# A change to a kernel

A Trainium2 kernel in raw Bass. Each change is traced through the code before it is run; then its result is given, and at the end why.

## The inputs

The reference program's inputs, by name, type and shape:

~~~text
L0_attn_x: float32 [4, 512, 128]
L0_attn_w_q: float32 [128, 128]
L0_attn_w_k: float32 [128, 128]
L0_attn_w_v: float32 [128, 128]
L0_attn_w_o: float32 [128, 128]
L0_ffn_router_w: float32 [8, 128]
L0_ffn_router_b: float32 [8]
L0_ffn_expert_w: float32 [8, 128, 128]
L0_ffn_expert_b: float32 [8, 128]
L0_c: float32 [4, 128]
L0_wmod: float32 [128, 768]
~~~

## The kernel

This version passes the check below.

~~~python
from contextlib import ExitStack
import concourse.bass as bass
from concourse import mybir
F32 = mybir.dt.float32
BF16 = mybir.dt.bfloat16
ALU = mybir.AluOpType
ACT = mybir.ActivationFunctionType
AX_X = mybir.AxisListType.X
B, S, D = 4, 512, 128
H, HD, E = 16, 8, 8
P = 128
NT = S // P
G = 4
UB = H // G
NU = B * UB
TU = G * NT
TILES = NU * TU
PARTS = 3
ROWS = PARTS * PARTS * HD
PAD = 96
MROW = 96
SLOT = 2 * HD
EPS = 1e-5
SUMMED = 2
BANKS = ((0,), (1,), (2, 3))
TB = G * len(BANKS)
TILE_ORDER = (0, 2, 1, 3)
ST_LAG = 26
PV_LAG = ST_LAG + TU + 1
PV_STEPS = 11
def first_query(j):
    return P * min(j, SUMMED)
def place(j, q):
    return (S - P) * j + q
def bank_step(s):
    n, i = divmod(s, NT)
    return n * len(BANKS) + i if i < len(BANKS) and 0 <= n < NU * G else None
def schedule():
    at = {e: {} for e in ("pe", "act", "dve", "pool", "sp")}
    def put(step, batch, part, **stage):
        for engine, name in stage.items():
            for one in ([name] if isinstance(name, str) else name):
                at[engine].setdefault(step, []).append((one, batch, part))
    period = TILES // B
    for b in range(B):
        r = period * (b - 1) + 9 if b else -40
        put(r - 3, b, 0, dve="ln_stats")
        put(r - 2, b, 0, pool="ln_scale")
        put(r, b, 0, act="ln_apply")
        put(r + 3, b, 0, pe="x_turn")
        put(r + 4, b, 0, act="h_make")
        for n, p in enumerate((5, 7, 13, 15)):
            if b:
                put(r + p, b, n, pe="project")
                put(r + p + 1, b, n, dve="rotate")
            else:
                put(r + (5, 6, 8, 8)[n], b, n, pe="project_first", dve="rotate_first")
        cutter = "pool" if b else "dve"
        for x, o in ((0, 9), (1, 17)) if b else ((0, 7), (1, 8)):
            put(r + o, b, x, **{cutter: "rope_add"})
            put(r + o + 1, b, x, act="part_one")
            put(r + o + 2, b, x, **{cutter: "rest_one"})
            put(r + o + 3, b, x, act="part_two")
            put(r + o + 4, b, x, **{cutter: "part_three"})
            o = o + 7 if b else o + 1
            for n, name in enumerate(LOADS):
                put(r + o + 2 * n, b, x, **{"pool" if (b, x) == (0, 1) and n < 2 else "sp": name})
        v = r + 37 if b else r + 17
        put(v, b, 0, pe="project_v")
        put(v + 1, b, 0, act="v_make")
    put(-42, 0, 0, dve="silu")
    put(-41, 0, 0, dve="modulation")
    put(-38, 0, 0, pe="gate_make")
    put(-36, 0, 1, pe="gate_make")
    for g in range(2):
        put(-20, 0, g, dve="gate")
    for u in range(NU):
        s = TU * (u + 1)
        put(s, u, 0, pool="max_split")
        put(s + 4, u, 0, pe="max_turn")
        put(s + 4, u, 0, act="max_copy")
        put(s + 4, u, 0, sp="max_load")
    for b in range(B):
        e = period * b
        for w in range(2):
            o = e + TU + PV_LAG + PV_STEPS + 2 * TU * w
            put(o, b, w, act="o_copy")
            put(o + 2, b, w, pe="o_turn")
            put(o + 3, b, w, dve="o_norm")
        o += 4
        put(o, b, 0, pe="n_turn")
        put(o + 1, b, 0, act="n_copy")
        put(o + 2, b, 0, pe="out_project")
        put(o + 3, b, 0, dve="residual")
        put(o + 4, b, 1, dve="ln_stats")
        put(o + 5, b, 1, pool="ln_scale")
        put(o + 7, b, 1, act="ln_apply")
        put(o + 12, b, 1, pe="x_turn")
        put(o + 13, b, 1, act="h_make")
        put(o + 14, b, 0, pe="route")
        put(o + 15, b, 0, act="route_copy")
        put(o + 16, b, 0, pe="route_turn")
        put(o + 17, b, 0, dve="logits")
        put(o + 18, b, 0, act="route_exp")
        put(o + 19, b, 0, dve="choose")
        put(o + 22, b, 0, pe="choice_turn")
        put(o + 23, b, 0, act="choice_copy")
        o = e + 2 * period
        for x, p in enumerate((2, 6, 10, 18, 26, 28, 30, 32)):
            put(o + p, b, x, pe="spread")
            put(o + p + 1, b, x, dve="mask")
            if x == 0:
                put(o + p, b, 0, pe="bias")
            else:
                put(o + p, b, x - 1, pe="expert")
        put(o + p + 2, b, E - 1, pe="expert")
        put(o + p + 3, b, 0, dve="finish", sp="store")
    return at
FILLS = ("x_turn", "project", "project_v", "max_turn", "o_turn", "n_turn", "out_project", "route",
         "route_turn", "choice_turn", "spread")
CUTS = ("rope_add", "rest_one", "part_three")
LOADS = ("load_one", "load_two", "load_three")
def fill_numbers(pe_stages):
    n, order = {}, 0
    for step in sorted(pe_stages):
        for stage in pe_stages[step]:
            if stage[0] in FILLS:
                n[stage] = order
                order += 1
    return n
def numbers(stages, name):
    n = {}
    for step in sorted(stages):
        for stage in stages[step]:
            if stage[0] == name:
                n[stage[1:]] = len(n)
    return n
def reuse(act_stages, fill):
    read_by = {"ln_apply": "x_turn", "o_copy": "o_turn"}
    before, free = None, {}
    for step in sorted(act_stages):
        for stage in act_stages[step]:
            if stage[0] in read_by:
                if before:
                    free[stage] = fill[before] + 1
                before = (read_by[stage[0]], *stage[1:])
    return free
def adaln_block(nc, x, cT, wmod, w_qk, w_v, w_o, rope, ident, identb, kpad, w_route, b_route, ranks,
                w_experts, b_experts, out):
    at = schedule()
    fill = fill_numbers(at["pe"])
    ln_no = numbers(at["act"], "ln_apply")
    xn_free = reuse(at["act"], fill)
    first, last = min(min(v) for v in at.values()), max(max(v) for v in at.values())
    steps = range(first, last + 1)
    with ExitStack() as ctx:
        def sb(name, shape, dt=F32):
            return ctx.enter_context(nc.sbuf_tensor(name, shape, dt))
        def psum(name):
            return ctx.enter_context(nc.psum_tensor(name, [P, 512], F32))
        def sem(name):
            return ctx.enter_context(nc.semaphore(name))
        ident_s = sb("ident_s", [P, P])
        identb_s = sb("identb_s", [P, P], BF16)
        rope_s = sb("rope_s", [P, 4, S])
        wqk_s = sb("wqk_s", [P, 4, P])
        wv_s = sb("wv_s", [P, P])
        wog = sb("wog", [P, B, P])
        wr_s = sb("wr_s", [P, 32])
        br_s = sb("br_s", [P, E])
        ranks_s = sb("ranks_s", [P, E])
        we_s = sb("we_s", [P, E, P])
        be_s = sb("be_s", [P, NT * P])
        ones_w = sb("ones_w", [P, 2, 32])
        minus_half = sb("minus_half", [P, NT])
        c_s = sb("c_s", [P, B])
        c_e = sb("c_e", [P, B])
        silu = sb("silu", [P, B])
        modc = sb("modc", [P, 4, B])
        gate = sb("gate", [P, B * D])
        xs = sb("xs", [P, B, NT, D])
        stats = sb("stats", [P, NT, 6])
        mv = sb("mv", [P, NT, 2])
        lnw = sb("lnw", [P, 3, NT])
        xn = sb("xn", [P, NT, D])
        osum = xn[:, :, :].rearrange("p j d -> p (j d)")
        hT = sb("hT", [P, 2, S])
        rot = sb("rot", [P, 2, S])
        qk = sb("qk", [P, S])
        part = sb("part", [P, 2, PARTS, S], BF16)
        qrows = sb("qrows", [P, 2, H * S], BF16)
        krows = sb("krows", [P, 2, H * S], BF16)
        vals = sb("vals", [P, 2, NT, H, 32])
        negmax = sb("negmax", [P, 2, TU])
        mrest = sb("mrest", [P, TU])
        mparts = sb("mparts", [P, 2, PARTS, TU], BF16)
        mturned = sb("mturned", [PARTS * TU, 2, P], BF16)
        probs = sb("probs", [P, 2, G, place(NT - 1, S)])
        wmod_s = probs[:, 1, 0, 0:6 * D]
        wo_s = probs[:, 1, 1, 0:P]
        upper = sb("upper", [P, G, S])
        dsum = sb("dsum", [P, 2, 2, NT, 8])
        den = sb("den", [P, NT, 8])
        rden = sb("rden", [P, NT, 8])
        on = sb("on", [P, NT, 2, 8, HD])
        onT = sb("onT", [P, S])
        gate_a = onT
        lgT = sb("lgT", [P, P])
        choiceT = lgT
        lg = sb("lg", [P, 4, NT, E])
        rsmall = sb("rsmall", [P, 4, NT])
        choice = sb("choice", [P, NT, 32])
        choiceb = sb("choiceb", [P, NT, E], BF16)
        hm = sb("hm", [P, 2, S])
        s_ps = [psum(f"s_ps{i}") for i in range(3)]
        t_ps = [psum(f"t_ps{i}") for i in range(2)]
        o_ps, y_ps, side = psum("o_ps"), psum("y_ps"), psum("side")
        sideb = side[:, :].bitcast(BF16)
        first_banks = (s_ps[0], s_ps[1], s_ps[2], t_ps[1])
        side4 = side[:, :].rearrange("p (j c) -> p j c", j=NT)
        in_x = [sem(f"in_x{b}") for b in range(B)]
        in_c, in_mod, in_ident, in_qk, in_rope, in_v = (
            sem(n) for n in ("in_c", "in_mod", "in_ident", "in_qk", "in_rope", "in_v"))
        in_wo, in_pad, in_moe = sem("in_wo"), sem("in_pad"), sem("in_moe")
        rows_in = [[sem(f"{n}rows_in{i}") for i in range(2)] for n in "qk"]
        early_k_in = sem("early_k_in")
        max_in = [sem(f"max_in{i}") for i in range(2)]
        stored = sem("stored")
        c_exp, silu_done, mod_made, modc_done, gate_done = (
            sem(n) for n in ("c_exp", "silu_done", "mod_made", "modc_done", "gate_done"))
        fixed_set = sem("fixed_set")
        ln_stats_done, ln_scaled, xn_done = sem("ln_stats_done"), sem("ln_scaled"), sem("xn_done")
        side_full, side_read = sem("side_full"), sem("side_read")
        roped, one_done, rest_done, two_done, three_done = (
            sem(n) for n in ("roped", "one_done", "rest_done", "two_done", "three_done"))
        s_full, max_done, max_parts = (sem(n) for n in ("s_full", "max_done", "max_parts"))
        t_full, exp_done, masked, upper_used, pv_done = (
            sem(n) for n in ("t_full", "exp_done", "masked", "upper_used", "pv_done"))
        o_copied = sem("o_copied")
        lg_done, lg_exp, chosen, weighed = (sem(n) for n in ("lg_done", "lg_exp", "chosen", "weighed"))
        first_made = sem("first_made")
        summed, dsum_set = sem("summed"), sem("dsum_set")
        experts_done, y_read, y_done = sem("experts_done"), sem("y_read"), sem("y_done")
        dve_chain, pool_chain = sem("dve_chain"), sem("pool_chain")
        def sums_to(n):
            return n // NT * SUMMED + sum(j < SUMMED for j in TILE_ORDER[:n % NT + 1])
        def unit(n):
            return n // TU, n % TU // NT, TILE_ORDER[n % NT]
        def diagonal(u, g):
            a = probs[:, u % 2, g, 0:P]
            return bass.AP(a.tensor, a.offset, [a.ap[0], [place(1, P) - place(0, 0), NT], [1, P]])
        def load(queue, b, xq, i):
            rows = (qrows, krows)[xq]
            queue.wait_ge((one_done, two_done, three_done)[i], 2 * b + xq + 1)
            if b >= 2:
                queue.wait_ge(t_full, TB * UB * (b - 1))
            for j in range(PARTS):
                r = HD * (PARTS * i + j if xq == 0 else PARTS * j + i)
                queue.dma_start(rows[r:r + HD, b % 2, :], part[:, xq, i, :]).then_inc(
                    early_k_in if (b, xq) == (0, 1) and i < 2 else rows_in[xq][b % 2], 16)
        def loaded(b, x):
            n = 16 * PARTS * PARTS * (b // 2 + 1)
            if x == 0 or b % 2:
                return [(rows_in[x][b % 2], n)]
            early = 16 * PARTS * 2
            return [(rows_in[x][0], n - early), (early_k_in, early)]
        def cut_buffers(b, x):
            return (upper[:, 0:2, :], upper[:, 2, :]) if b == 0 and x == 1 else (rot, qk[:, :])
        def cut(engine, name, b, x):
            turned, whole = cut_buffers(b, x)
            if name == "rope_add":
                if b:
                    engine.wait_ge(side_read, fill["project", b, 2 * x + 1] + 1)
                if b:
                    engine.wait_ge(three_done, 2 * b + x)
                engine.tensor_tensor(whole, turned[:, 0, :], turned[:, 1, :], ALU.add).then_inc(roped, 1)
                engine.wait_ge(roped, 2 * b + x + 1)
            if name == "rest_one":
                engine.wait_ge(one_done, 2 * b + x + 1)
                engine.tensor_tensor(whole, whole, part[:, x, 0, :], ALU.subtract).then_inc(rest_done, 1)
                engine.wait_ge(rest_done, 2 * b + x + 1)
            if name == "part_three":
                engine.wait_ge(two_done, 2 * b + x + 1)
                engine.tensor_tensor(part[:, x, 2, :], whole, part[:, x, 1, :],
                                     ALU.subtract).then_inc(three_done, 1)
        block = ctx.enter_context(nc.Block())
        @block.sync
        def _(sp):
            def token_rows(a, b):
                return a[b].rearrange("(j p) d -> p j d", p=P)
            sp.dma_start(xs[:, 0], token_rows(x, 0)).then_inc(in_x[0], 16)
            sp.dma_start(ident_s[:, :], ident).then_inc(in_ident, 16)
            sp.dma_start(identb_s[:, :], identb).then_inc(in_ident, 16)
            sp.dma_start(wqk_s[:, :, :], w_qk).then_inc(in_qk, 16)
            sp.dma_start(rope_s[:, :, :], rope).then_inc(in_rope, 16)
            sp.dma_start(wv_s[:, :], w_v).then_inc(in_v, 16)
            for i in range(2):
                sp.dma_start(qrows[ROWS:PAD, i, :], kpad[0:PAD - ROWS, :]).then_inc(in_pad, 16)
                sp.dma_start(krows[ROWS:MROW + PARTS, i, :], kpad).then_inc(in_pad, 16)
            sp.dma_start(wo_s, w_o).then_inc(in_wo, 16)
            for b in range(1, B):
                sp.dma_start(xs[:, b], token_rows(x, b)).then_inc(in_x[b], 16)
            for dst, src in ((wr_s[:, :], w_route), (br_s[:, :], b_route), (ranks_s[:, :], ranks),
                             (we_s[:, :, :], w_experts), (be_s[:, :], b_experts)):
                sp.dma_start(dst, src).then_inc(in_moe, 16)
            for s in steps:
                for name, b, p in at["sp"].get(s, []):
                    if name in LOADS:
                        load(sp, b, p, LOADS.index(name))
                    if name == "max_load":
                        sp.wait_ge(side_read, fill["max_turn", b, 0] + 1)
                        h = G * (b % UB)
                        sp.dma_start(qrows[MROW:MROW + PARTS, b // UB % 2, h * S:(h + G) * S],
                                     mturned[:, b % 2, :]).then_inc(max_in[b % 2], 16)
                    if name == "store":
                        sp.wait_ge(y_done, b + 1)
                        sp.dma_start(token_rows(out, b), xs[:, b]).then_inc(stored, 16)
            sp.wait_ge(stored, 16 * B)
        @block.tensor
        def _(pe):
            pe.wait_ge(silu_done, 1)
            pe.wait_ge(in_mod, 16)
            for n, j in enumerate((0, 1, 3, 4)):
                mm = pe.matmul(t_ps[0][:, n * B:(n + 1) * B], wmod_s[:, j * D:(j + 1) * D], silu[:, :],
                               start=(n == 0), stop=True, skip_group_check=True)
            mm.then_inc(mod_made, 1)
            def begin(stage):
                if fill[stage]:
                    pe.wait_ge(side_read, fill[stage])
            def turn(src, stage):
                for j in range(NT):
                    mm = pe.transpose(side[:, j * P:(j + 1) * P], src(j), ident_s[:, :])
                mm.then_inc(side_full, 1)
            def side_stage(stage):
                name, b, p = stage
                if name in FILLS:
                    begin(stage)
                if name == "x_turn":
                    pe.wait_ge(in_ident, 32)
                    for j in range(NT):
                        pe.wait_ge(xn_done, NT * ln_no[b, p] + j + 1)
                        mm = pe.transpose(side[:, j * P:(j + 1) * P], xn[:, j, :], ident_s[:, :])
                    mm.then_inc(side_full, 1)
                if name == "gate_make":
                    bank, j = ((o_ps, 2), (y_ps, 5))[p]
                    for i in range(B):
                        mm = pe.matmul(bank[:, i * D:(i + 1) * D], silu[:, i:i + 1].broadcast_to((P, P)),
                                       wmod_s[:, j * D:(j + 1) * D], start=(i == 0), stop=True,
                                       skip_group_check=True)
                    mm.then_inc(mod_made, 1)
                if name == "project_first":
                    pe.wait_ge(in_qk, 16)
                    pe.wait_ge(side_read, fill["x_turn", b, 0] + 1)
                    pe.matmul(first_banks[p][:, :], wqk_s[:, p, :], hT[:, 0, :], start=True,
                              stop=True).then_inc(first_made, 1)
                if name == "project":
                    pe.wait_ge(in_qk, 16)
                    if p == 0:
                        pe.wait_ge(side_read, fill["x_turn", b, 0] + 1)
                    pe.matmul(side[:, :], wqk_s[:, p, :], hT[:, 0, :], start=True, stop=True).then_inc(side_full, 1)
                if name == "project_v":
                    pe.wait_ge(in_v, 16)
                    for j in range(NT):
                        mm = pe.matmul(side[:, j * P:(j + 1) * P], hT[:, 0, j * P:(j + 1) * P], wv_s[:, :],
                                       start=(j == 0), stop=True, skip_group_check=True)
                    mm.then_inc(side_full, 1)
                if name == "max_turn":
                    pe.wait_ge(max_parts, b + 1)
                    pe.transpose(sideb[0:PARTS * TU, 0:P], mparts[:, b % 2].rearrange("p a t -> p (a t)"),
                                 identb_s[:, :]).then_inc(side_full, 1)
                if name == "o_turn":
                    pe.wait_ge(o_copied, 2 * b + p + 1)
                    turn(lambda j: osum[:, j * P:(j + 1) * P], stage)
                if name == "n_turn":
                    pe.wait_ge(side_read, fill["o_turn", b, 1] + 1)
                    turn(lambda j: on[:, j].rearrange("p w g d -> p (w g d)"), stage)
                if name == "out_project":
                    pe.wait_ge(side_read, fill["n_turn", b, 0] + 1)
                    pe.wait_ge(gate_done, 1)
                    for j in range(NT):
                        mm = pe.matmul(side[:, j * P:(j + 1) * P], onT[:, j * P:(j + 1) * P], wog[:, b, :],
                                       start=(j == 0), stop=True, skip_group_check=True)
                    mm.then_inc(side_full, 1)
                if name == "route":
                    pe.wait_ge(side_read, fill["x_turn", b, 1] + 1)
                    pe.wait_ge(in_moe, 80)
                    for j in range(NT):
                        mm = pe.matmul(side[32 * j:32 * j + 32, 0:P], wr_s[:, :], hT[:, 1, j * P:(j + 1) * P],
                                       start=True, stop=True)
                    mm.then_inc(side_full, 1)
                if name == "route_turn":
                    pe.wait_ge(side_read, fill["route", b, 0] + 1)
                    pe.transpose(side[:, 0:P], lgT[:, :], ident_s[:, :]).then_inc(side_full, 1)
                if name == "choice_turn":
                    pe.wait_ge(chosen, 2 * b + 2)
                    pe.transpose(side[:, 0:P], choice[:, :, :].rearrange("p j e -> p (j e)"),
                                 ident_s[:, :]).then_inc(side_full, 1)
                if name == "bias":
                    pe.wait_ge(side_read, fill["choice_turn", b, 0] + 1)
                    pe.wait_ge(gate_done, 2)
                    if b:
                        pe.wait_ge(y_read, b)
                    pe.matmul(y_ps[:, :], choiceT[:, :], be_s[:, :], start=True, stop=False, skip_group_check=True)
                if name == "spread":
                    for j in range(NT):
                        mm = pe.matmul(side[:, j * P:(j + 1) * P], choiceb[:, j, p:p + 1].broadcast_to((P, P)),
                                       identb_s[:, :], start=(j == 0), stop=True, skip_group_check=True)
                    mm.then_inc(side_full, 1)
                if name == "expert":
                    pe.wait_ge(side_read, fill["spread", b, p] + 1)
                    for j in range(NT):
                        mm = pe.matmul(y_ps[:, j * P:(j + 1) * P], hm[:, p % 2, j * P:(j + 1) * P], we_s[:, p, :],
                                       start=False, stop=(p == E - 1), skip_group_check=True)
                    mm.then_inc(experts_done, 1)
            def score(n):
                u, g, j = unit(n)
                b, h = u // UB, G * (u % UB) + g
                if n % (TILES // B) == 0:
                    pe.wait_ge(in_pad, 64)
                    for xq in range(2):
                        for semaphore, value in loaded(b, xq):
                            pe.wait_ge(semaphore, value)
                if n >= 3:
                    if unit(n - 3)[2] < SUMMED:
                        pe.wait_ge(summed, sums_to(n - 3))
                    else:
                        pe.wait_ge(max_done, n - 2)
                pe.matmul(s_ps[n % 3][:, :], qrows[0:PAD, b % 2, h * S + j * P:h * S + (j + 1) * P],
                          krows[0:PAD, b % 2, h * S:(h + 1) * S], start=True, stop=True).then_inc(s_full, 1)
            def score_turned(n):
                u, g, k = n // TB, n % TB // len(BANKS), n % len(BANKS)
                b, h = u // UB, G * (u % UB) + g
                if n % TB == 0:
                    pe.wait_ge(max_in[u % 2], 16 * (u // 2 + 1))
                if n >= 2:
                    pe.wait_ge(exp_done, n - 1)
                at_col = 0
                for j in BANKS[k]:
                    q = first_query(j)
                    mm = pe.matmul(t_ps[n % 2][:, at_col:at_col + S - q],
                                   krows[0:MROW + PARTS, b % 2, h * S + j * P:h * S + (j + 1) * P],
                                   qrows[0:MROW + PARTS, b % 2, h * S + q:(h + 1) * S],
                                   start=(at_col == 0), stop=True, skip_group_check=True)
                    at_col += S - q
                mm.then_inc(t_full, 1)
            after = [j for j in range(NT) if j * P > first_query(j)]
            kinds = [("upper", 0)] + [("values", j) for j in range(NT)] + [("after", j) for j in after]
            products = {i * (PV_STEPS - 1) // (len(kinds) - 1): kind for i, kind in enumerate(kinds)}
            def value_step(n):
                u, i = n // TU, n % TU
                b, w, r = u // UB, u % UB // 2, u % 2
                if i == 0:
                    pe.wait_ge(masked, G * (u + 1))
                    pe.wait_ge(fixed_set, 1)
                    pe.wait_ge(gate_done, 1)
                    if r == 0 and u >= 2:
                        pe.wait_ge(o_copied, u // 2)
                    if u % UB == 0:
                        pe.wait_ge(side_read, fill["project_v", b, 0] + 1)
                kind, j = products.get(i, (None, 0))
                for g in range(G):
                    rows = slice(32 * g, 32 * g + 32)
                    if kind == "upper":
                        mm = pe.matmul(o_ps[rows, :], ones_w[:, r, :], upper[:, g, :], start=(r == 0), stop=False,
                                       skip_group_check=True)
                        if g == G - 1:
                            mm.then_inc(upper_used, 1)
                    if kind == "after":
                        q = first_query(j)
                        mm = pe.matmul(o_ps[rows, q:j * P], ones_w[:, r, :],
                                       probs[:, u % 2, g, place(j, q):place(j, j * P)],
                                       start=False, stop=False, skip_group_check=True)
                    if kind == "values":
                        mm = pe.matmul(o_ps[rows, j * P:S], vals[:, b % 2, j, 8 * r + 4 * w + g, :],
                                       probs[:, u % 2, g, place(j, j * P):place(j, S)],
                                       start=False, stop=(j == NT - 1), skip_group_check=True)
                if i == max(products):
                    mm.then_inc(pv_done, 1)
            for s in steps:
                if 0 <= s < TILES:
                    score(s)
                n = bank_step(s - ST_LAG)
                if n is not None:
                    score_turned(n)
                if 0 <= s - PV_LAG < TILES:
                    value_step(s - PV_LAG)
                for stage in at["pe"].get(s, []):
                    side_stage(stage)
        @block.scalar
        def _(act):
            act.dma_start(c_s[:, :], cT).then_inc(in_c, 16)
            act.dma_start(wmod_s, wmod).then_inc(in_mod, 16)
            act.wait_ge(in_c, 16)
            act.activation(c_e[:, :], c_s[:, :], ACT.Exp, scale=-1.0).then_inc(c_exp, 1)
            def side_stage(stage):
                name, b, p = stage
                if name == "ln_apply":
                    n = ln_no[b, p]
                    act.wait_ge(ln_scaled, n + 1)
                    if stage in xn_free:
                        act.wait_ge(side_full, xn_free[stage])
                    for j in range(NT):
                        act.activation(xn[:, j, :], xs[:, b, j, :], ACT.Identity, bias=lnw[:, 2, j:j + 1],
                                       scale=lnw[:, 1, j:j + 1]).then_inc(xn_done, 1)
                if name == "h_make":
                    act.wait_ge(modc_done, 1)
                    act.wait_ge(side_full, fill["x_turn", b, p] + 1)
                    act.activation(hT[:, p, :], side[:, :], ACT.Identity, bias=modc[:, 2 * p, b:b + 1],
                                   scale=modc[:, 2 * p + 1, b:b + 1]).then_inc(side_read, 1)
                if name == "part_one":
                    act.wait_ge(roped, 2 * b + p + 1)
                    if b:
                        for semaphore, value in loaded(b - 1, p):
                            act.wait_ge(semaphore, value)
                    act.copy(part[:, p, 0, :], cut_buffers(b, p)[1]).then_inc(one_done, 1)
                if name == "part_two":
                    act.wait_ge(rest_done, 2 * b + p + 1)
                    act.copy(part[:, p, 1, :], cut_buffers(b, p)[1]).then_inc(two_done, 1)
                if name == "v_make":
                    act.wait_ge(side_full, fill["project_v", b, 0] + 1)
                    act.wait_ge(fixed_set, 1)
                    if b >= 2:
                        act.wait_ge(pv_done, UB * (b - 1))
                    src = side[:, :].rearrange("p (j r h d) -> p j r h d", j=NT, r=2, h=8)
                    for r in range(2):
                        last_op = act.copy(vals[:, b % 2, :, 8 * r:8 * r + 8, SLOT * r:SLOT * r + HD], src[:, :, r])
                    last_op.then_inc(side_read, 1)
                if name == "max_copy":
                    act.wait_ge(side_full, fill["max_turn", b, 0] + 1)
                    if b >= 2:
                        act.wait_ge(max_in[b % 2], 16 * (b // 2))
                    act.copy(mturned[:, b % 2, :], sideb[0:PARTS * TU, 0:P]).then_inc(side_read, 1)
                if name == "o_copy":
                    act.wait_ge(pv_done, UB * b + 2 * p + 2)
                    act.wait_ge(side_full, xn_free[stage])
                    act.copy(osum, o_ps[:, :]).then_inc(o_copied, 1)
                if name == "n_copy":
                    act.wait_ge(side_full, fill["n_turn", b, 0] + 1)
                    act.copy(onT[:, :], side[:, :]).then_inc(side_read, 1)
                if name == "route_copy":
                    act.wait_ge(side_full, fill["route", b, 0] + 1)
                    act.copy(lgT[:, :], side[:, 0:P]).then_inc(side_read, 1)
                if name == "route_exp":
                    act.wait_ge(lg_done, b + 1)
                    act.activation(lg[:, 2], lg[:, 1], ACT.Exp).then_inc(lg_exp, 1)
                if name == "choice_copy":
                    act.wait_ge(side_full, fill["choice_turn", b, 0] + 1)
                    act.copy(choiceT[:, :], side[:, 0:P]).then_inc(side_read, 1)
            def sum_tile(n):
                u, g, j = unit(n)
                act.wait_ge(max_done, n + 1)
                if n == 0:
                    act.wait_ge(dsum_set, 1)
                if u >= 2 * UB and n % TU == 0:
                    act.wait_ge(side_read, fill["o_turn", u // UB - 2, 1] + 1)
                later = s_ps[n % 3][:, (j + 1) * P:S]
                act.activation(later, later, ACT.Exp, bias=negmax[:, u % 2, NT * g + j:NT * g + j + 1],
                               accum_out=dsum[:, u // UB % 2, u % UB // 2, j, 2 * g + u % 2:2 * g + u % 2 + 1]
                               ).then_inc(summed, 1)
            def exponentials(n):
                u, g, k = n // TB, n % TB // len(BANKS), n % len(BANKS)
                act.wait_ge(t_full, n + 1)
                if n == TB:
                    act.wait_ge(gate_done, 1)
                if n % TB == 0 and u >= 2:
                    act.wait_ge(pv_done, u - 1)
                j, tiles = BANKS[k][0], len(BANKS[k])
                width = S - first_query(j)
                a = probs[:, u % 2, g, place(j, first_query(j)):place(j, S)]
                dst = bass.AP(a.tensor, a.offset, [a.ap[0], [place(1, 0), tiles], [1, width]])
                src = t_ps[n % 2][:, 0:width * tiles].rearrange("p (j q) -> p j q", j=tiles)
                act.activation(dst, src, ACT.Exp).then_inc(exp_done, 1)
            for s in steps:
                n = s - 1
                if 0 <= n < TILES and unit(n)[2] < SUMMED:
                    sum_tile(n)
                for stage in at["act"].get(s, []):
                    side_stage(stage)
                n = bank_step(s - ST_LAG)
                if n is not None:
                    exponentials(n)
        @block.vector
        def _(dve):
            chain = [0]
            def link(ins):
                chain[0] += 1
                ins.then_inc(dve_chain, 1)
                dve.wait_ge(dve_chain, chain[0])
            def side_stage(stage):
                name, b, p = stage
                if name == "silu":
                    dve.wait_ge(c_exp, 1)
                    link(dve.tensor_scalar(c_e[:, :], c_e[:, :], 1.0, None, ALU.add))
                    link(dve.reciprocal(c_e[:, :], c_e[:, :]))
                    dve.tensor_tensor(silu[:, :], c_s[:, :], c_e[:, :], ALU.mult).then_inc(silu_done, 1)
                if name == "modulation":
                    dve.wait_ge(mod_made, 1)
                    for n, one in enumerate((0.0, 1.0, 0.0, 1.0)):
                        ins = dve.tensor_scalar(modc[:, n, :], t_ps[0][:, n * B:(n + 1) * B], one, None, ALU.add)
                    ins.then_inc(modc_done, 1)
                if name == "gate":
                    dve.wait_ge(mod_made, p + 2)
                    g, made = ((gate_a, o_ps), (gate, y_ps))[p]
                    link(dve.tensor_scalar(hm[:, p, :], made[:, :], 0.0, 2.0, ALU.is_ge, ALU.mult))
                    link(dve.tensor_scalar(hm[:, p, :], hm[:, p, :], 1.0, None, ALU.subtract))
                    link(dve.tensor_tensor(g[:, :], made[:, :], hm[:, p, :], ALU.mult))
                    ins = dve.scalar_tensor_tensor(g[:, :], g[:, :], 0.25, hm[:, p, :], ALU.max, ALU.mult)
                    if p == 0:
                        link(ins)
                        dve.wait_ge(in_wo, 16)
                        ins = dve.tensor_tensor(wog[:, :, :], gate_a[:, :].rearrange("p (b d) -> p b d", b=B),
                                                wo_s.unsqueeze(1).broadcast_to((P, B, P)), ALU.mult)
                    ins.then_inc(gate_done, 1)
                    dve.wait_ge(gate_done, p + 1)
                if name == "rotate_first":
                    dve.wait_ge(in_rope, 16)
                    dve.wait_ge(first_made, p + 1)
                    link(dve.tensor_tensor(cut_buffers(0, p // 2)[0][:, p % 2, :], first_banks[p][:, :], rope_s[:, p, :], ALU.mult))
                if name in CUTS:
                    cut(dve, name, b, p)
                if name == "ln_stats":
                    n = ln_no[b, p]
                    if p == 0:
                        dve.wait_ge(in_x[b], 16)
                    for j in range(NT):
                        ins = dve.bn_stats(stats[:, j, :], xs[:, b, j, :])
                    link(ins)
                    if n:
                        dve.wait_ge(ln_scaled, n)
                    for j in range(NT):
                        ins = dve.bn_aggr(mv[:, j, :], stats[:, j, :])
                    ins.then_inc(ln_stats_done, 1)
                    dve.wait_ge(ln_stats_done, n + 1)
                if name == "rotate":
                    dve.wait_ge(in_rope, 16)
                    dve.wait_ge(side_full, fill["project", b, p] + 1)
                    if 2 * b + p // 2:
                        dve.wait_ge(roped, 2 * b + p // 2)
                    dve.tensor_tensor(rot[:, p % 2, :], side[:, :], rope_s[:, p, :],
                                      ALU.mult).then_inc(side_read, 1)
                if name == "o_norm":
                    dve.wait_ge(summed, sums_to(TU * (UB * b + 2 * p + 2) - 1))
                    dve.wait_ge(side_full, fill["o_turn", b, p] + 1)
                    v = side[:, :].rearrange("p (j g c) -> p j g c", j=NT, g=8)
                    if b and p == 0:
                        dve.wait_ge(side_full, fill["n_turn", b - 1, 0] + 1)
                    link(dve.tensor_tensor(den[:, :, :], v[:, :, :, HD], dsum[:, b % 2, p], ALU.add))
                    link(dve.reciprocal(rden[:, :, :], den[:, :, :]))
                    dve.tensor_tensor(on[:, :, p], v[:, :, :, 0:HD],
                                      rden[:, :, :].unsqueeze(3).broadcast_to((P, NT, 8, HD)),
                                      ALU.mult).then_inc(side_read, 1)
                if name == "residual":
                    dve.wait_ge(side_full, fill["out_project", b, 0] + 1)
                    dve.tensor_tensor(xs[:, b], side4, xs[:, b], ALU.add).then_inc(side_read, 1)
                    dve.wait_ge(side_read, fill["out_project", b, 0] + 1)
                if name == "logits":
                    dve.wait_ge(side_full, fill["route_turn", b, 0] + 1)
                    if b:
                        dve.wait_ge(lg_exp, b)
                    turned = side[:, 0:P].rearrange("p (j e) -> p j e", j=NT)
                    dve.tensor_tensor(lg[:, 0], turned[:, :, 0:E], br_s[:, :].unsqueeze(1).broadcast_to((P, NT, E)),
                                      ALU.add).then_inc(side_read, 1)
                    dve.wait_ge(side_read, fill["route_turn", b, 0] + 1)
                    link(dve.tensor_reduce(rsmall[:, 0, :], lg[:, 0], AX_X, ALU.max))
                    dve.tensor_tensor(lg[:, 1], lg[:, 0], rsmall[:, 0, :].unsqueeze(2).broadcast_to((P, NT, E)),
                                      ALU.subtract).then_inc(lg_done, 1)
                if name == "choose":
                    dve.wait_ge(lg_done, b + 1)
                    link(dve.tensor_scalar(lg[:, 3], lg[:, 1], 0.0, None, ALU.is_ge))
                    link(dve.tensor_tensor(lg[:, 3], lg[:, 3], ranks_s[:, :].unsqueeze(1).broadcast_to((P, NT, E)),
                                           ALU.mult))
                    link(dve.tensor_reduce(rsmall[:, 1, :], lg[:, 3], AX_X, ALU.min))
                    if b:
                        dve.wait_ge(experts_done, E * b)
                    dve.tensor_tensor(choice[:, :, 0:E], lg[:, 3],
                                      rsmall[:, 1, :].unsqueeze(2).broadcast_to((P, NT, E)),
                                      ALU.is_equal).then_inc(chosen, 1)
                    dve.wait_ge(chosen, 2 * b + 1)
                    dve.tensor_copy(choiceb[:, :, :], choice[:, :, 0:E]).then_inc(chosen, 1)
                    dve.wait_ge(lg_exp, b + 1)
                    link(dve.tensor_reduce(rsmall[:, 2, :], lg[:, 2], AX_X, ALU.add))
                    link(dve.reciprocal(rsmall[:, 3, :], rsmall[:, 2, :]))
                if name == "mask":
                    dve.wait_ge(side_full, fill["spread", b, p] + 1)
                    if E * b + p >= 2:
                        dve.wait_ge(experts_done, E * b + p - 1)
                    dve.tensor_tensor(hm[:, p % 2, :], side[:, :], hT[:, 1, :], ALU.mult).then_inc(side_read, 1)
                if name == "finish":
                    dve.wait_ge(experts_done, E * (b + 1))
                    for j in range(NT):
                        ins = dve.scalar_tensor_tensor(hm[:, 0, j * P:(j + 1) * P], y_ps[:, j * P:(j + 1) * P],
                                                       rsmall[:, 3, j:j + 1], gate[:, b * D:(b + 1) * D],
                                                       ALU.mult, ALU.mult)
                    ins.then_inc(y_read, 1)
                    dve.wait_ge(y_read, b + 1)
                    dve.tensor_tensor(xs[:, b], hm[:, 0, :].rearrange("p (j d) -> p j d", j=NT), xs[:, b],
                                      ALU.add).then_inc(y_done, 1)
            def maximum(n):
                u, g, j = unit(n)
                i = NT * g + j
                dve.wait_ge(s_full, n + 1)
                if n % TU == 0 and u >= 2:
                    dve.wait_ge(max_parts, u - 1)
                dve.tensor_reduce(negmax[:, u % 2, i:i + 1], s_ps[n % 3][:, :], AX_X, ALU.max,
                                  negate=True).then_inc(max_done, 1)
            dve.memset(dsum[:, :, :, :, :], 0.0).then_inc(dsum_set, 1)
            link(dve.memset(choice[:, :, :], 0.0))
            for s in steps:
                for stage in at["dve"].get(s, []):
                    side_stage(stage)
                if 0 <= s < TILES:
                    maximum(s)
        @block.gpsimd
        def _(pool):
            chain = [0]
            def link(ins):
                chain[0] += 1
                ins.then_inc(pool_chain, 1)
                pool.wait_ge(pool_chain, chain[0])
            def fixed():
                link(pool.memset(minus_half[:, :], -0.5))
            def fixed_values():
                pool.memset(ones_w[:, :, :], 0.0)
                link(pool.memset(vals[:, :, :, :, :], 0.0))
                for r in range(2):
                    at_ones = slice(SLOT * r + HD, SLOT * r + 2 * HD)
                    pool.memset(ones_w[:, r, at_ones], 1.0)
                    for i in range(2):
                        ins = pool.memset(vals[:, i, :, 8 * r:8 * r + 8, at_ones], 1.0)
                ins.then_inc(fixed_set, 1)
            def side_stage(stage):
                name, b, p = stage
                if name == "ln_scale":
                    n = ln_no[b, p]
                    pool.wait_ge(ln_stats_done, n + 1)
                    if n:
                        pool.wait_ge(xn_done, NT * n)
                    link(pool.tensor_scalar(lnw[:, 0, :], mv[:, :, 1], EPS, 1.0, ALU.add, ALU.mult))
                    link(pool.tensor_tensor(lnw[:, 1, :], lnw[:, 0, :], minus_half[:, :], ALU.pow))
                    link(pool.tensor_tensor(lnw[:, 2, :], mv[:, :, 0], lnw[:, 1, :], ALU.mult))
                    pool.tensor_scalar(lnw[:, 2, :], lnw[:, 2, :], -1.0, 0.0, ALU.mult, ALU.add).then_inc(ln_scaled, 1)
                if name in CUTS:
                    cut(pool, name, b, p)
                if name in LOADS:
                    load(pool, b, p, LOADS.index(name))
                if name == "max_split":
                    m = mparts[:, b % 2]
                    pool.wait_ge(max_done, TU * (b + 1))
                    if b >= 2:
                        pool.wait_ge(side_full, fill["max_turn", b - 2, 0] + 1)
                    link(pool.tensor_scalar(m[:, 0, :], negmax[:, b % 2, :], 1.0, 0.0, ALU.mult, ALU.add))
                    link(pool.tensor_tensor(mrest[:, :], negmax[:, b % 2, :], m[:, 0, :], ALU.subtract))
                    link(pool.tensor_scalar(m[:, 1, :], mrest[:, :], 1.0, 0.0, ALU.mult, ALU.add))
                    pool.tensor_tensor(m[:, 2, :], mrest[:, :], m[:, 1, :], ALU.subtract).then_inc(max_parts, 1)
            def mask(u, g):
                pool.wait_ge(exp_done, TB * u + len(BANKS) * (g + 1))
                if u and g == 0:
                    pool.wait_ge(upper_used, u)
                d = diagonal(u, g)
                link(pool.affine_select(out=upper[:, g, :].rearrange("p (j q) -> p j q", j=NT), in_=d,
                                        compare_op=ALU.is_ge, fill=0.0, base=-1, pattern=[[0, NT], [-1, P]],
                                        channel_multiplier=1))
                pool.affine_select(out=d, in_=d, compare_op=ALU.is_ge, fill=0.0, base=0,
                                   pattern=[[0, NT], [1, P]], channel_multiplier=-1).then_inc(masked, 1)
            fixed()
            fixed_values()
            for s in steps:
                n = s - ST_LAG
                if 0 <= n < TILES and n % NT == NT - 1:
                    mask(n // TU, n % TU // NT)
                for stage in at["pool"].get(s, []):
                    side_stage(stage)
def kernel(L0_attn_x, L0_attn_w_q, L0_attn_w_k, L0_attn_w_v, L0_attn_w_o, L0_ffn_router_w, L0_ffn_router_b,
           L0_ffn_expert_w, L0_ffn_expert_b, L0_c, L0_wmod):
    import numpy as np
    import concourse.bacc as bacc
    from concourse.bass_utils import run_bass_kernel_spmd
    bf16 = mybir.dt.np(mybir.dt.bfloat16)
    def by_dim(w, swap):
        t = np.asarray(w).reshape(H, HD, D).transpose(2, 1, 0)
        return (t[:, [1, 0, 3, 2, 5, 4, 7, 6]] if swap else t).reshape(D, D)
    w_qk = np.stack([by_dim(L0_attn_w_q, 0), by_dim(L0_attn_w_q, 1), by_dim(L0_attn_w_k, 0),
                     by_dim(L0_attn_w_k, 1)], axis=1)
    w_v = np.asarray(L0_attn_w_v).reshape(2, 2, G, HD, D).transpose(4, 1, 0, 2, 3).reshape(D, D)
    w_o = np.asarray(L0_attn_w_o).T.reshape(2, 2, G, HD, D).transpose(0, 2, 1, 3, 4).reshape(D, D)
    w_route = np.zeros((D, 32), np.float32)
    w_route[:, :E] = np.asarray(L0_ffn_router_w).T
    b_experts = np.zeros((NT, 32, NT, D), np.float32)
    for j in range(NT):
        b_experts[j, :E, j] = np.asarray(L0_ffn_expert_b)
    half = np.arange(HD // 2, dtype=np.float32)
    freq = np.float32(10000.0) ** (-(half * np.float32(2.0) / np.float32(HD)))
    angle = (np.arange(S, dtype=np.float32)[:, None] * freq[None, :]).astype(np.float32)
    cos, sin = np.cos(angle).astype(np.float32), np.sin(angle).astype(np.float32)
    rope = np.zeros((HD, H, 4, S), np.float32)
    for d in range(HD):
        signed = sin[:, d // 2] if d % 2 else -sin[:, d // 2]
        for n, table in enumerate((cos[:, d // 2], signed)):
            rope[d, :, n] = table / np.sqrt(np.float32(HD))
            rope[d, :, 2 + n] = table
    kpad = np.zeros((MROW + PARTS - ROWS, H * S), bf16)
    kpad[MROW - ROWS:] = 1
    arrays = {
        "x": L0_attn_x, "cT": np.asarray(L0_c).T, "wmod": L0_wmod, "w_qk": w_qk, "w_v": w_v, "w_o": w_o,
        "rope": rope.reshape(P, 4, S), "ident": np.eye(P, dtype=np.float32), "identb": np.eye(P).astype(bf16),
        "kpad": kpad, "w_route": w_route,
        "b_route": np.broadcast_to(np.asarray(L0_ffn_router_b), (P, E)),
        "ranks": np.broadcast_to(np.arange(E, dtype=np.float32) - E, (P, E)),
        "w_experts": np.asarray(L0_ffn_expert_w).transpose(2, 0, 1),
        "b_experts": b_experts.reshape(P, NT * D),
    }
    nc = bacc.Bacc("TRN2", target_bir_lowering=False, num_devices=1)
    held, args = {}, []
    for name, a in arrays.items():
        a = np.ascontiguousarray(a)
        held[f"in_{name}"] = a
        args.append(nc.dram_tensor(f"in_{name}", a.shape, mybir.dt.from_np(a.dtype), kind="ExternalInput").ap())
    args.append(nc.dram_tensor("out_0", (B, S, D), F32, kind="ExternalOutput").ap())
    adaln_block(nc, *args)
    r = run_bass_kernel_spmd(nc, [held], core_ids=[0])
    return r.results[0]["out_0"]
~~~

## The check

Each version is built for the chip and then run in the instruction-level simulator with its race detector on. The run must end, and the outputs must be finite and agree with the reference within bounds. A version can fail by a data race, a semaphore race, a deadlock, NaN or inf, wrong values, a read of memory that it has not written, or a refusal by the build. The simulator fills memory that was never written with NaN and refuses most reads of bytes that still belong to an earlier tile.

## Change 1, to the kernel above

~~~diff
--- before.py
+++ after.py
@@ -313,9 +313,11 @@
                         sp.dma_start(qrows[MROW:MROW + PARTS, b // UB % 2, h * S:(h + G) * S],
                                      mturned[:, b % 2, :]).then_inc(max_in[b % 2], 16)
                     if name == "store":
-                        sp.wait_ge(y_done, b + 1)
-                        sp.dma_start(token_rows(out, b), xs[:, b]).then_inc(stored, 16)
-            sp.wait_ge(stored, 16 * B)
+                        pieces = [(j, j + 1) for j in range(NT)] if b == B - 1 else [(0, NT)]
+                        for j, z in pieces:
+                            sp.wait_ge(y_done, NT * b + z)
+                            sp.dma_start(token_rows(out, b)[:, j:z], xs[:, b, j:z]).then_inc(stored, 16)
+            sp.wait_ge(stored, 16 * (B - 1 + NT))
         @block.tensor
         def _(pe):
             pe.wait_ge(silu_done, 1)
@@ -399,7 +401,7 @@
                     pe.wait_ge(side_read, fill["choice_turn", b, 0] + 1)
                     pe.wait_ge(gate_done, 2)
                     if b:
-                        pe.wait_ge(y_read, b)
+                        pe.wait_ge(y_read, NT * b)
                     pe.matmul(y_ps[:, :], choiceT[:, :], be_s[:, :], start=True, stop=False, skip_group_check=True)
                 if name == "spread":
                     for j in range(NT):
@@ -409,9 +411,8 @@
                 if name == "expert":
                     pe.wait_ge(side_read, fill["spread", b, p] + 1)
                     for j in range(NT):
-                        mm = pe.matmul(y_ps[:, j * P:(j + 1) * P], hm[:, p % 2, j * P:(j + 1) * P], we_s[:, p, :],
-                                       start=False, stop=(p == E - 1), skip_group_check=True)
-                    mm.then_inc(experts_done, 1)
+                        pe.matmul(y_ps[:, j * P:(j + 1) * P], hm[:, p % 2, j * P:(j + 1) * P], we_s[:, p, :],
+                                  start=False, stop=(p == E - 1), skip_group_check=True).then_inc(experts_done, 1)
             def score(n):
                 u, g, j = unit(n)
                 b, h = u // UB, G * (u % UB) + g
@@ -671,7 +672,7 @@
                                            ALU.mult))
                     link(dve.tensor_reduce(rsmall[:, 1, :], lg[:, 3], AX_X, ALU.min))
                     if b:
-                        dve.wait_ge(experts_done, E * b)
+                        dve.wait_ge(experts_done, NT * E * b)
                     dve.tensor_tensor(choice[:, :, 0:E], lg[:, 3],
                                       rsmall[:, 1, :].unsqueeze(2).broadcast_to((P, NT, E)),
                                       ALU.is_equal).then_inc(chosen, 1)
@@ -683,18 +684,21 @@
                 if name == "mask":
                     dve.wait_ge(side_full, fill["spread", b, p] + 1)
                     if E * b + p >= 2:
-                        dve.wait_ge(experts_done, E * b + p - 1)
+                        dve.wait_ge(experts_done, NT * (E * b + p - 1))
                     dve.tensor_tensor(hm[:, p % 2, :], side[:, :], hT[:, 1, :], ALU.mult).then_inc(side_read, 1)
                 if name == "finish":
-                    dve.wait_ge(experts_done, E * (b + 1))
-                    for j in range(NT):
-                        ins = dve.scalar_tensor_tensor(hm[:, 0, j * P:(j + 1) * P], y_ps[:, j * P:(j + 1) * P],
-                                                       rsmall[:, 3, j:j + 1], gate[:, b * D:(b + 1) * D],
-                                                       ALU.mult, ALU.mult)
-                    ins.then_inc(y_read, 1)
-                    dve.wait_ge(y_read, b + 1)
-                    dve.tensor_tensor(xs[:, b], hm[:, 0, :].rearrange("p (j d) -> p j d", j=NT), xs[:, b],
-                                      ALU.add).then_inc(y_done, 1)
+                    def add(j):
+                        dve.wait_ge(y_read, NT * b + j + 1)
+                        dve.tensor_tensor(xs[:, b, j, :], hm[:, 0, j * P:(j + 1) * P], xs[:, b, j, :],
+                                          ALU.add).then_inc(y_done, 1)
+                    for j in range(NT):
+                        dve.wait_ge(experts_done, NT * (E * (b + 1) - 1) + j + 1)
+                        dve.scalar_tensor_tensor(hm[:, 0, j * P:(j + 1) * P], y_ps[:, j * P:(j + 1) * P],
+                                                 rsmall[:, 3, j:j + 1], gate[:, b * D:(b + 1) * D],
+                                                 ALU.mult, ALU.mult).then_inc(y_read, 1)
+                        if j:
+                            add(j - 1)
+                    add(NT - 1)
             def maximum(n):
                 u, g, j = unit(n)
                 i = NT * g + j
@@ -763,8 +767,9 @@
                 pool.affine_select(out=d, in_=d, compare_op=ALU.is_ge, fill=0.0, base=0,
                                    pattern=[[0, NT], [1, P]], channel_multiplier=-1).then_inc(masked, 1)
             fixed()
-            fixed_values()
             for s in steps:
+                if s == first + 2:
+                    fixed_values()
                 n = s - ST_LAG
                 if 0 <= n < TILES and n % NT == NT - 1:
                     mask(n // TU, n % TU // NT)
~~~

### Trace

1. The hunks in diff order.
 - SP `store`: the last batch stores `xs` in four pieces, the others in one; the `y_done` thresholds and the final `stored` total change.
 - PE `bias`: waits `y_read` at `NT * b`.
 - PE `expert`: every one of its four matmuls into `y_ps` increments `experts_done`.
 - DVE `choose` and `mask`: `experts_done` thresholds are scaled by NT.
 - DVE `finish`: waits per column block j, reads one block of `y_ps`, and interleaves the adds into `xs`; `y_read` and `y_done` count four per batch.
 - Pool: `fixed_values()` moves from before the loop to step `first + 2`.

2. Store. The b = 0 pieces are `[(0, 4)]`, so SP waits `y_done` >= 4; b = 1 waits 8, b = 2 waits 12. For b = 3 the waits are 13, 14, 15, 16. `finish` increments `y_done` once per `add(j)`, four per batch, so the totals are 4, 8, 12, 16. The shapes are `token_rows(out, b)[:, j:z]`, [128, 1, 128], and `xs[:, b, j:z]`, the same. The DMAs number 3 + 4 = 7, so `stored` reaches 112, and `16 * (B - 1 + NT)` is 112. That wait takes the full count, so sharing the semaphore is harmless. While piece 0 is read, DVE writes `xs[:, 3, 1, :]`, which is disjoint. Closed.

3. Counts of `experts_done`. Each expert adds 4, so a batch adds 32 and the total is 128. `choose` at b = 1 waits 32, all of batch 0's experts. `mask` at b = 0, p = 2 waits 4 * 1 = 4, which is expert 0 finished with `hm[:, 0]`. At b = 1, p = 0 it waits 4 * 7 = 28, expert 6, the last reader of `hm[:, 0]`. At b = 3, p = 7 it waits 4 * 30 = 120, and expert 29 in global order (b = 3, p = 5) ends at exactly 120. Only PE increments, and the Trainium skill states that matmuls complete in program order, so a threshold has one meaning. No semaphore race here.

4. `y_read`. `bias` at b = 1 waits 4, at b = 3 waits 12. `finish` adds 4 per batch, so all block reads of the previous batch are over before `start=True` overwrites `y_ps`. Closed.

5. `finish` data flow in SBUF. The order for b = 0 is: wait 29, block 0, wait 30, block 1, wait `y_read` 1, add 0, wait 31, block 2, wait `y_read` 2, add 1, wait 32, block 3, wait 3, add 2, wait 4, add 3. Each add reads `hm[:, 0, j*P:(j+1)*P]` after its own `y_read` increment, so the same-engine read after write has its wait. Writes go to `hm[:, 0]`, while expert 7 reads `hm[:, 1]` (7 % 2 = 1); expert 6's reads ended before count 28, below the first wait of 29. `rsmall[:, 3]` was linked in `choose`, and `gate` is covered by `gate_done`. No deadlock: PE's expert 7 waits only `side_read` of its spread, incremented by `mask` 7, which is earlier in the DVE program.

6. `finish` and PSUM. Is the bank quiet while DVE reads it? `y_ps = psum("y_ps")` is `[P, 512]` F32, 2048 bytes per partition, exactly one bank. Expert 7 issues four matmuls, to columns 0:128, 128:256, 256:384 and 384:512 of that one bank on all 128 partitions. Their counts at b = 0 are 29, 30, 31, 32. DVE waits only for 29, then reads `y_ps[:, 0:128]`. Matmul j = 1 follows matmul 0 at once on PE; no line makes it wait for `y_read`. So the DVE read of block 0 is unordered against the writes of blocks 1, 2 and 3.

7. Do disjoint columns excuse it? The Trainium skill's PSUM page says that two engines on one bank and quadrant at once collide, whether they touch the same bytes or disjoint columns, and that the semaphore guard must be by bank and quadrant, not by address. Both operands span partitions 0 to 127, so every quadrant is shared. The bank is not split anywhere.

8. Can timing keep them apart? After count 29 three float32 matmuls remain in the PE program with no wait between them. DVE is already parked at `wait_ge(experts_done, 29)` or close to it: after `mask` 7 it has only the `maximum` calls (none once steps pass TILES, as in the last batch) before `finish`. Its read can therefore start while matmuls 1 to 3 write. For b = 3 nothing else fills DVE, so the overlap is the intended effect of the change. In the version before, the only increment was on the fourth matmul, so the bank was finished before the read.

9. Do the other stages leave the bank rule intact? `expert` 0 through 6 have no DVE reader of `y_ps`; `mask` reads `side`, which has its own fill and read counts. `bias` waits the whole `y_read`. Only the final expert of each batch is exposed, four times in the run.

10. Pool move. `ln_stats` is put at -43 for batch 0 (r = -40, r - 3), and that is the least step, so `first + 2` is -41. `ln_scale` at -42 uses `minus_half` from `fixed()`, still before the loop and linked. `fixed_values()` at -41 then sets `ones_w` and `vals`. The readers are `v_make` at r + 17 = -23 with `act.wait_ge(fixed_set, 1)`, and `value_step` with `pe.wait_ge(fixed_set, 1)`. The `pool_chain` counts come from the running `chain[0]`, so the new order renumbers them consistently. `ln_scale` waits on DVE `ln_stats`, which waits only `in_x[0]`; no cycle. Closed.

11. Weighing. All counts, shapes, SBUF orders and the Pool move hold. The one fault is the DVE read of `y_ps` at count 29 + j beside PE's later matmuls into the same bank, first met in batch 0's `finish`. The values would still be those of finished columns if the simulator ignored banks, so wrong values are not the expected form. The forecast is a PSUM bank conflict between PE's write and DVE's read, reported as a data race.

Verdict before the run: it fails with a data race (chance of passing: 16 in 100).

### Result

The version failed with a data race.

~~~text
PsumBankConflict: PSUM bank conflict (core 0): DVE READ(y_ps) and the earlier PE WRITE(y_ps) both use PSUM bank 6, partitions 0-31, and nothing orders them: the earlier instruction is PE instruction #644 and engine DVE is only synchronized with PE instructions through #641.
Prior Instruction I-1299 :  PE Matmult out=[dt.float32@y_ps_set+384:[[512, 128], [1, 128]]] in=[dt.float32@we_s_set+896:[[1024, 128], [1, 128]], dt.float32@hm_set+896:[[1024, 128], [1, 128]]] start_tensor_calc=False stop_tensor_calc=True tile_size=(128, 128) tile_position=(0, 0)  update:S[experts_done]++1
Current Instruction I-3829 : DVE TensorScalarPtr wait:S[experts_done]>=29 out=[dt.float32@hm_set:[[1024, 128], [1, 128]]] in=[dt.float32@y_ps_set:[[512, 128], [1, 128]], dt.float32@rsmall_set+12:[[16, 128], [1, 1]], dt.float32@gate_set:[[512, 128], [1, 128]]] op0=AluOpType.mult reverse0=False op1=AluOpType.mult reverse1=False apply_transpose=False is_tensor_scalar_addr=False is_scalar_tensor_tensor=True is_tensor_tensor_scan=False negate_second_output=False  update:S[y_read]++1
~~~

## Trying a fix

Steps 6 to 8 found this fault. The DVE read waits for `experts_done` >= 29, which is PE #641; #644 writes `y_ps_set+384`, block 3 of the same bank 6. `finish` must wait for the last expert's fourth matmul, count 32 in batch 0.

~~~diff
--- before.py
+++ after.py
@@ -692,6 +692,6 @@
                         dve.tensor_tensor(xs[:, b, j, :], hm[:, 0, j * P:(j + 1) * P], xs[:, b, j, :],
                                           ALU.add).then_inc(y_done, 1)
-                    for j in range(NT):
-                        dve.wait_ge(experts_done, NT * (E * (b + 1) - 1) + j + 1)
+                    dve.wait_ge(experts_done, NT * E * (b + 1))
+                    for j in range(NT):
                         dve.scalar_tensor_tensor(hm[:, 0, j * P:(j + 1) * P], y_ps[:, j * P:(j + 1) * P],
                                                  rsmall[:, 3, j:j + 1], gate[:, b * D:(b + 1) * D],
~~~

The waits become 32, 64, 96 and 128, exactly the increments PE issues by the end of each batch, so every write to `y_ps` precedes the first block read. The next batch's `bias` still waits for all four `y_read` counts. The block reads, adds and piecewise store stay. No new semaphore or buffer appears. The remaining risk is a fault hidden later in the run, chiefly in the four last stores, whose counts 13 to 16 and total 112 agree. Chance of passing: 93 in 100.

The patched version passed the check.

The run confirms that waiting for all four matmuls of the batch's last expert clears the conflict, and that the moved `fixed_values()`, the block adds and the split store pass with it; the patched version was not run on a chip. The patch cures the fault. It gives up the intended overlap of reading one block while PE writes the next. The four increments per expert remain, though every wait now takes a multiple of `NT`.

## Why change 1 failed

The deciding rule is the Trainium skill's PSUM page: two engines on one bank and quadrant at the same time collide even at disjoint columns. The fault is real on a chip where the accesses overlap: the page measured error 1004, with colliding reads mostly wrong (this kernel not run there). Before the change, one increment on each expert's fourth matmul and one wait for `E * (b + 1)` protected the four reads.

The trace in hindsight. Steps 6 and 7 decided it: one bank, disjoint columns, and a count that covers only the first matmul, with the rule quoted by bank and quadrant.

Two clauses are false. Step 3 calls expert 6 "the last reader of `hm[:, 0]`"; it is only the last PE reader, because `finish` of batch 0 writes `hm[:, 0]` and its adds read it later, on DVE. The threshold 28 still serves PE. Step 10 counts `v_make` among the readers, though it writes `vals`, and puts it at r + 17 = -23; that is the step of `project_v`, and `put(v + 1, b, 0, act="v_make")` puts `v_make` at -22. Its `act.wait_ge(fixed_set, 1)` guards it at either step, so the conclusion of step 10 stands.

The patched version keeps the split store, the rescaled `experts_done` thresholds in `choose` and `mask`, the per-block adds and the moved `fixed_values()`. Its pass settles for the simulator the conclusions of steps 2, 3, 4 and 10 and the `y_read` order of the adds in step 5; the per-block `experts_done` waits of step 5 are not in that version.

To carry over. When a wait is refined to release one column block of a PSUM tile at a time, check whether the producer's remaining writes go to the same 2 KiB bank and quadrants. If they do, and reader and producer are different engines, each of those writes must be ordered before or after the read. Waiting for the last of them, as here, is one way; making the producer hold the rest until the read is done is another.
